# A change to a kernel

A Trainium2 kernel in raw Bass. Each change is traced through the code before it is run; then its result is given, and at the end why.

## The inputs

From the reference program:

~~~python
kernel_name = 'mk_adaln_ffn_d2_seqx_r4_0d8ace'
~~~

The reference program's inputs, by name, type and shape:

~~~text
x: float32 [128, 64, 1024]
itok_B_0_15: int32 [128]
itok_B_6_15: int32 [128]
L0_cond_weights: float32 [16, 64, 64]
L0_ffn_W_base: float32 [1024, 1024]
L0_ffn_b_base: float32 [1024]
L0_ffn_W_router: float32 [8, 1024]
L0_ffn_A: float32 [8, 16, 1024]
L0_ffn_B: float32 [8, 1024, 16]
L1_cond_base_weight: float32 [1024, 1024]
L1_cond_base_bias: float32 [1024]
L1_cond_lora_A_w: float32 [32, 16, 1024]
L1_cond_lora_B_w: float32 [32, 1024, 16]
L1_ffn_weight: float32 [1024, 1024]
L1_ffn_bias: float32 [1024]
L1_ffn_input_scale: float32 [1]
L1_ffn_weight_scale: float32 [1]
~~~

## The kernel

This version passes the check below. Parts that the changes do not touch are left out, as marked.

~~~python
from contextlib import ExitStack
import numpy as np
import concourse.bass as bass
from concourse import mybir
F32 = mybir.dt.float32
F32R = mybir.dt.float32r
BF16 = mybir.dt.bfloat16
U32 = mybir.dt.uint32
I32 = mybir.dt.int32
ALU = mybir.AluOpType
ACT = mybir.ActivationFunctionType
AXIS = mybir.AxisListType
P = 128
BATCH, CH, D = 128, 64, 1024
TILES = BATCH * CH // P
PER_TILE = P // CH
KC = D // P
HALF = 512
EXPERTS, RANK = 8, 16
# ... lines 20 to 22 left out
LR = PER_TILE * RANK
# ... lines 24 to 26 left out
G0_COL = (0, 256, 640)
# ... lines 28 to 51 stand in the diff
    with ExitStack() as whole:
        def sb(name, shape, dt, stack=whole):
            return stack.enter_context(nc.sbuf_tensor(name, shape, dt))
        def sem(name):
            return whole.enter_context(nc.semaphore(name))
        bank_g = whole.enter_context(nc.psum_tensor("bank_g", [P, 3, 512], F32))
# ... lines 58 to 64 stand in the diff
        w1l_k = w1l[:, :].rearrange("p (k n) -> p k n", k=KC)
        wq = sb("wq", [P, KC, D], BF16)
        ident = sb("ident", [P, P], F32)
        ident_b = sb("ident_b", [P, P], BF16)
        slot_mask = sb("slot_mask", [P, LR], F32)
        ids0_sb = sb("ids0_sb", [1, BATCH], I32)
        ids1_sb = sb("ids1_sb", [1, BATCH], I32)
        s_in_sb = sb("s_in_sb", [P, 1], F32)
        s_w_sb = sb("s_w_sb", [P, 1], F32)
        inv_in = sb("inv_in", [P, 1], F32)
# ... lines 75 to 80 stand in the diff
        raw = sb("raw", [P, 2, HALF], F32)
        a_raw = raw[:, :, :].rearrange("p b (j c) -> p b j c", j=PER_TILE)
        s_ids = sem("s_ids")
        s_const = sem("s_const")
        s_ident = sem("s_ident")
# ... lines 86 to 88 left out
        with ExitStack() as p1:
            w0h = sb("w0h", [P, KC, W0_COLS], F32R, p1)
# ... lines 91 to 105 stand in the diff
            top_sum = sb("top_sum", [P, 1], F32, p1)
            top_inv = sb("top_inv", [P, 1], F32, p1)
            expo = sb("expo", [P, EXPERTS], F32, p1)
            probs = sb("probs", [P, 2 * EXPERTS], F32, p1)
# ... lines 110 to 141 left out
            hwtl_done = sem("hwtl_done")
# ... lines 143 to 148 stand in the diff
            pool_lo = sem("pool_lo")
# ... lines 150 to 167 left out
            def pool_places(n):
                kind, u, v = pool_units[n]
                if kind == "A":
                    src = a1[4 * u:4 * u + 4].rearrange("i p c -> p i c")
                    to = [a1_dram[4 * u:4 * u + 4, :, s * P:(s + 1) * P].rearrange("i p c -> p i c") for s in range(2)]
                elif kind == "B":
                    src = b1[u * P:(u + 1) * P, v * HALF:(v + 1) * HALF]
                    to = [b1_dram[u * P:(u + 1) * P, s, v * HALF:(v + 1) * HALF] for s in range(2)]
                else:
                    cols = slice(G1_AT[v], G1_AT[v] + G1_BASE[v])
                    src = w1t[u * P:(u + 1) * P, G1_COL[v]:G1_COL[v] + G1_BASE[v]]
                    return src, G1_BASE[v], w1h_k[:, u, cols], w1l_k[:, u, cols], None
                cols = slice(n * HALF, (n + 1) * HALF)
# ... lines 181 to 188 stand in the diff
            h_masked = sb("h_masked", [P, LR], F32, p2)
            h_stack = sb("h_stack", [P, STACK], F32, p2)
            ht = sb("ht", [STACK, P], F32R, p2)
            val = sb("val", [P, D], F32, p2)
# ... lines 193 to 195 left out
            rq = sb("rq", [P, D], BF16, p2)
            rqt = sb("rqt", [P, D], BF16, p2)
# ... lines 198 to 201 left out
            x1_loaded = [sem(f"x1_loaded{b}") for b in range(2)]
# ... lines 203 to 206 left out
            bias_loaded = sem("bias_loaded")
# ... lines 208 to 213 stand in the diff
            stack_done = sem("stack_done")
            ht_ps = sem("ht_ps")
            ht_done = sem("ht_done")
# ... lines 217 to 220 left out
            shifted_done = sem("shifted_done")
# ... lines 222 to 233 stand in the diff
                sp.dma_start(ids0_sb[:, :], ids0.rearrange("(a n) -> a n", a=1)).then_inc(s_ids, 16)
                sp.dma_start(xbuf[:, 0, :], x_t[0]).then_inc(x_loaded[0], 16)
                sp.wait_ge(s_ids, 16)
                sp.wait_ge(wbd_zeroed, 1)
                def load_cond(t, b):
                    for j in range(PER_TILE):
                        which = sp.value_load(ids0_sb[0:1, bass.ds(PER_TILE * t + j, 1)], min_val=0, max_val=15)
                        rows = slice(j * CH, (j + 1) * CH)
                        sp.dma_start(wbd[rows, b, rows],
                                     wc[bass.ds(which, 1)].rearrange("a c d -> (a c) d")).then_inc(wc_loaded[b], 16)
                load_cond(0, 0)
                for n, unit in enumerate(w0_units):
# ... lines 246 to 249 left out
                    if n == KC - 1:
# ... lines 251 to 253 left out
                        sp.dma_start(xbuf[:, 1, :], x_t[1]).then_inc(x_loaded[1], 16)
                        load_cond(1, 1)
                sp.dma_start(ids1_sb[:, :], ids1.rearrange("(a n) -> a n", a=1)).then_inc(s_ids, 16)
                def load_pool_piece(n):
# ... lines 258 to 264 stand in the diff
                    load_wq_piece(n)
                def feed(t):
                    for n in pool_pieces(t):
                        sp.wait_ge(pool_lo, n + 1)
                        kind = pool_units[n][0]
                        _, _, hi, lo, to = pool_places(n)
                        if to:
                            for dram, part in zip(to, (hi.bitcast(F32), lo.bitcast(F32))):
                                if kind == "A":
                                    part = part.rearrange("p (i c) -> p i c", i=4)
                                sp.dma_start(dram, part).then_inc(split_stored, 16)
# ... lines 276 to 299 stand in the diff
                def load_a(which, b, j):
                    sp.dma_start(a_raw[:, b, j, :], a1_dram[bass.ds(which, 1)].rearrange("a p c -> (a p) c"))\
                      .then_inc(a_loaded[b], 16)
                def load_b(which, b, j):
                    for s, part in enumerate((0, 0, 1)):
                        row = s * LR + j * RANK
                        sp.dma_start(b_stack[b][row:row + RANK, :].bitcast(F32),
                                     b1_ids[bass.ds(which, 1), :, part, :].rearrange("a r n -> (a r) n"))\
                          .then_inc(b_loaded[b], 16)
                sp.wait_ge(s_ids, 32)
                sp.wait_ge(split_stored, 32 * tables)
# ... lines 311 to 359 stand in the diff
            def _(pool):
                pool.memset(wbd[:, :, :], 0.0).then_inc(wbd_zeroed, 1)
                pool.memset(ones[:, :], 1.0).then_inc(ones_set, 1)
                pool.memset(ident[:, :], 0.0).then_inc(s_ident, 1)
                pool.memset(ident_b[:, :], 0.0).then_inc(s_ident, 1)
                pool.wait_ge(s_ident, 2)
                for m in (ident, ident_b):
                    pool.affine_select(out=m[:, :], in_=m[:, :], compare_op=ALU.not_equal, fill=1.0, base=0,
                                       pattern=[[-1, P]], channel_multiplier=1).then_inc(s_ident, 1)
                pool.wait_ge(b_base_loaded, 16)
                def add_bias(t, b):
                    pool.wait_ge(st_ps[1], t + 1)
                    pool.tensor_tensor(xbuf[:, b, :], xbuf[:, b, :], b_base_sb[:, :], ALU.add).then_inc(xb_done, 1)
                def split(n):
# ... lines 374 to 378 left out
                    pool.tensor_scalar(hi, piece, 1.0, None, ALU.mult).then_inc(pool_hi, 1)
                    pool.wait_ge(pool_hi, n + 1)
                    pool.tensor_tensor(lo, piece, hi, ALU.subtract).then_inc(pool_lo, 1)
# ... lines 382 to 385 left out
                with pool.Fori(PREP_TILES, TILES - 1, 2) as i:
# ... lines 387 to 424 stand in the diff
                    for h in range(2):
                        act.wait_ge(st_ps[h], t + 1)
                        act.activation(st_h[:, h * HALF:(h + 1) * HALF], bank_t[:, h, :], ACT.Copy)\
                           .then_inc(hi_done[h], 1)
# ... lines 429 to 435 left out
                def tile(t, more):
                    act.wait_ge(negmax_done, t + 1)
                    act.activation(expo[:, :], bank_g[:, 0, ER:ER + EXPERTS], ACT.Exp, bias=negmax[:, :],
                                   accum_out=esum[:, :]).then_inc(exp_done, 1)
                    act.wait_ge(hwt_ps, t + 1)
                    act.activation(hwt_h[:, :], bank_m[:, 0:P], ACT.Copy).then_inc(hwth_done, 1)
                    if more:
                        st_hi(t + 1)
                tile(0, True)
                tile(1, True)
                with act.Fori(2, TILES - 3, 2) as i:
# ... lines 447 to 482 stand in the diff
                dve.memset(to_replace[:, :], -1.0).then_inc(replace_done, 1)
                dve.memset(slot_mask[:, :], 0.0).then_inc(mask_set, 1)
                dve.wait_ge(mask_set, 1)
                for j in range(PER_TILE):
                    dve.memset(slot_mask[j * CH:(j + 1) * CH, j * RANK:(j + 1) * RANK], 1.0).then_inc(mask_set, 1)
                def st_lo(t, h):
                    half = slice(h * HALF, (h + 1) * HALF)
                    dve.wait_ge(hi_done[h], t + 1)
                    dve.tensor_tensor(st_l[:, half], bank_t[:, h, :], st_h[:, half], ALU.subtract)\
                       .then_inc(lo_done[h], 1)
                for n, unit in enumerate(w0_units):
# ... lines 494 to 498 left out
                    else:
                        dve.tensor_tensor(lo, piece, hi, ALU.subtract).then_inc(w0_lo, 1)
# ... lines 501 to 506 left out
                dve.tensor_tensor(s_out[:, :], s_in_sb[:, :], s_w_sb[:, :], ALU.mult).then_inc(s_scale, 1)
                dve.wait_ge(s_scale, 3)
# ... lines 509 to 515 stand in the diff
                    dve.wait_ge(wq_step, base + 1)
                    dve.tensor_scalar(power.bitcast(U32), val.bitcast(U32), 0x7F800000, None, ALU.bitwise_and)\
                       .then_inc(wq_step, 1)
                    dve.wait_ge(wq_step, base + 2)
                    dve.tensor_scalar(power, power, MIN_NORMAL, ROUND_C, ALU.max, ALU.mult).then_inc(wq_step, 1)
                    dve.wait_ge(wq_step, base + 3)
                    dve.tensor_tensor(val, val, power, ALU.add).then_inc(wq_step, 1)
                    dve.wait_ge(wq_step, base + 4)
                    dve.tensor_tensor(to, val, power, ALU.subtract).then_inc(wq_step, 1)
                    dve.wait_ge(wq_step, base + 5)
# ... lines 526 to 532 stand in the diff
                       .then_inc(negmax_done, 1)
# ... lines 534 to 551 left out
                    dve.tensor_tensor(top_probs[:, :], probs[:, 0:EXPERTS], without_top[:, 0:EXPERTS],
                                      ALU.subtract).then_inc(top_done, 1)
# ... lines 554 to 556 left out
                    dve.scalar_tensor_tensor(hw[:, :].rearrange("p (e r) -> p e r", r=RANK),
                                             bank_g[:, 0, 0:ER].rearrange("p (e r) -> p e r", r=RANK),
                                             top_inv[:, :], gate, ALU.mult, ALU.mult).then_inc(hw_done, 1)
                    for u in wq_units[0:1]:
# ... lines 561 to 569 stand in the diff
                    for g in range(3):
                        dve.wait_ge(acc_ps[g], n)
                        width = G0_WIDTH[g] - G0_OUT[g]
# ... lines 573 to 585 stand in the diff
                    dve.tensor_scalar(power[:, :].bitcast(U32), val[:, :].bitcast(U32), 0x7F800000, None,
# ... lines 587 to 596 left out
                    dve.tensor_scalar(nan_or_0[:, :], rounded[:, :], OVERFLOW_C, 0.0, ALU.mult, ALU.mult)\
# ... lines 598 to 603 stand in the diff
                        half = slice(h * HALF, (h + 1) * HALF)
# ... lines 605 to 615 stand in the diff
                        last = dve.tensor_copy(h_stack[:, s * LR:(s + 1) * LR].bitcast(F32R), h_masked[:, :])
                    last.then_inc(h_hi_done, 1)
                    dve.wait_ge(h_hi_done, n)
                    dve.tensor_tensor(h_stack[:, LR:2 * LR], h_masked[:, :], h_stack[:, 0:LR], ALU.subtract)\
                       .then_inc(stack_done, 1)
# ... lines 621 to 632 stand in the diff
                tile(0, 0, 0, True)
                tile(1, 1, 1, True)
                with dve.Fori(2, TILES - 3, 2) as i:
                    tile(i, 0, 2, True)
                    tile(i + 1, 1, 2, True)
# ... lines 638 to 643 stand in the diff
            def _(pe):
                def cond(t, b, loads):
                    pe.wait_ge(x_loaded[b], 16 * loads)
                    pe.wait_ge(wc_loaded[b], 32 * loads)
                    for k in range(KC):
                        cols = slice((k % 4) * P, (k % 4 + 1) * P)
                        last = pe.matmul(bank_t[:, k // 4, cols], xbuf[:, b, k * P:(k + 1) * P], wbd[:, b, :],
# ... lines 651 to 653 left out
                def bank(g, n):
                    cols = slice(G0_START[g], G0_START[g] + G0_WIDTH[g])
                    to = bank_g[:, g, 0:G0_WIDTH[g]]
                    for k in range(KC):
                        if g == 0 and k == KC // 2:
                            pe.wait_ge(lo_done[1], n)
                        rows = slice(k * P, (k + 1) * P)
                        pe.matmul(to, st_h[:, rows], w0h[:, k, cols], start=(k == 0), stop=False)
                        pe.matmul(to, st_h[:, rows], w0l[:, k, cols], start=False, stop=False)
                        last = pe.matmul(to, st_l[:, rows], w0h[:, k, cols], start=False, stop=(k == KC - 1))
                    return last
                def tile(t, b, loads, prior, more):
                    n = t + 1
                    pe.wait_ge(lo_done[0], n)
                    for g in range(3):
                        if prior:
                            pe.wait_ge(x1_done[g], t)
                        else:
                            pe.wait_ge(w0_lo, w0_need[g])
                        last = bank(g, n)
                        if g == 0:
                            last.then_inc(h_ps, 1)
# ... lines 676 to 685 stand in the diff
                        cols = slice(G0_COL[g], G0_COL[g] + G0_WIDTH[g] - G0_OUT[g])
                        pe.matmul(to, hwt_h[:, :], b0h[:, cols], start=False, stop=False, skip_group_check=True)
# ... lines 688 to 703 stand in the diff
                tile(1, 1, 2, True, True)
                with pe.Fori(2, TILES - 3, 2) as i:
                    half = pe.snap(i // 2)
                    tile(i, 0, half + 1, True, True)
# ... lines 708 to 718 stand in the diff
                            pe.wait_ge(lo_done[1], TILES + n)
                        rows = slice(k * P, (k + 1) * P)
                        pe.matmul(to, st_h[:, rows], w1h_k[:, k, cols], start=(k == 0), stop=False)
# ... lines 722 to 741 stand in the diff
                    for g in range(3):
                        if lag:
# ... lines 744 to 781 stand in the diff
           L0_ffn_A, L0_ffn_B, L1_cond_base_weight, L1_cond_base_bias, L1_cond_lora_A_w, L1_cond_lora_B_w,
# ... lines 783 to 813 left out
~~~

## The check

Each version is built for the chip and then run in the instruction-level simulator with its race detector on. The run must end, and the outputs must be finite and agree with the reference within bounds. A version can fail by a data race, a semaphore race, a deadlock, NaN or inf, wrong values, a read of memory that it has not written, or a refusal by the build. The simulator fills memory that was never written with NaN and refuses most reads of bytes that still belong to an earlier tile.

## Change 1, to the kernel above

~~~diff
--- before.py
+++ after.py
@@ -28,24 +28,27 @@
 W0_COLS = ER + EXPERTS + D
 G1_BASE = (320, 352, 352)
 G1_COL = (0, 320, 672)
-G1_AT = (LR, 2 * LR + 320, 2 * LR + 320 + 352)
-W1_COLS = 2 * LR + D
+G1_AT = tuple(LR + c for c in G1_COL)
+W1_COLS = LR + D
 STACK = 3 * LR + 2
 ROUND_C = 1.5 * 2.0 ** 20
 MIN_NORMAL = 2.0 ** -6
 OVERFLOW_C = float(np.float32(2.0 ** 127 / 235.0))
 PREP_TILES = 14
-WQ_TILES = range(2, 10)
+WQ_TILES = range(2, 13)
+WQ_A_TILE = 3
+WQ_COLS = 256
+WQ_PIECES = D * D // P // WQ_COLS
 WQ_STEPS = 7
 POOL_PIECES_A_TILE = 3
-def row_of(t):
-    return t - 2 if t >= 2 else TILES - 2 + t
 def wq_pieces(t):
-    return [2 * WQ_TILES.index(t) + u for u in range(2)] if t in WQ_TILES else []
+    first = WQ_A_TILE * (t - WQ_TILES[0])
+    return range(first, min(first + WQ_A_TILE, WQ_PIECES)) if t in WQ_TILES else ()
 def build(nc, x, ids0, ids1, wc, m0, b0, b_base, w1t, base_bias, a1, b1, wf, bias2, s_in, s_w, out):
     x_t = x.rearrange("b c t -> (b c) t").rearrange("(n p) t -> n p t", p=P)
     out_t = out.rearrange("b c t -> (b c) t").rearrange("(n p) t -> n p t", p=P)
     x1_dram = nc.dram_tensor("x1_scratch", (TILES, P, D), F32, kind="Internal").ap()
+    x1t_dram = nc.dram_tensor("x1t_scratch", (TILES, P, D), F32, kind="Internal").ap()
     a1_dram = nc.dram_tensor("a1_split", (LORAS, P, 2 * KC * RANK), F32, kind="Internal").ap()
     b1_dram = nc.dram_tensor("b1_split", (LORAS * RANK, 2, D), F32, kind="Internal").ap()
     b1_ids = b1_dram.rearrange("(i r) s n -> i r s n", r=RANK)
@@ -58,7 +61,6 @@
         bank_t = whole.enter_context(nc.psum_tensor("bank_t", [P, 2, 512], F32))
         bank_f = whole.enter_context(nc.psum_tensor("bank_f", [P, 2, 512], F32))
         bank_m = whole.enter_context(nc.psum_tensor("bank_m", [P, 512], F32))
-        rq_ps = bank_m[:, :].bitcast(BF16)
         w1h = sb("w1h", [P, KC * W1_COLS], F32R)
         w1l = sb("w1l", [P, KC * W1_COLS], F32R)
         w1h_k = w1h[:, :].rearrange("p (k n) -> p k n", k=KC)
@@ -75,6 +77,7 @@
         inv_w = sb("inv_w", [P, 1], F32)
         s_out = sb("s_out", [P, 1], F32)
         ones = sb("ones", [P, 1], F32)
+        xbuf = sb("xbuf", [P, 2, D], F32)
         x1buf = sb("x1buf", [P, 2, D], F32)
         st_h = sb("st_h", [P, D], F32R)
         st_l = sb("st_l", [P, D], F32R)
@@ -91,15 +94,15 @@
             w0l = sb("w0l", [P, KC, W0_COLS], F32R, p1)
             b0h = sb("b0h", [P, D], F32R, p1)
             b0l = sb("b0l", [P, D], F32R, p1)
-            xbuf = sb("xbuf", [P, 2, D], F32, p1)
+            x1_blocks = sb("x1_blocks", [P, D], F32, p1)
             wbd = sb("wbd", [P, 2, P], F32, p1)
             b_base_sb = sb("b_base_sb", [P, D], F32, p1)
             hw = sb("hw", [P, ER], F32, p1)
             hwt_h = sb("hwt_h", [P, P], F32R, p1)
             hwt_l = sb("hwt_l", [P, P], F32R, p1)
-            wq_val = sb("wq_val", [P, 2, HALF], F32, p1)
-            wq_pow = sb("wq_pow", [P, HALF], F32, p1)
-            wq_nan = wq_pow[:, :].bitcast(BF16)[:, 0:HALF]
+            wq_val = sb("wq_val", [P, 2, WQ_COLS], F32, p1)
+            wq_pow = sb("wq_pow", [P, WQ_COLS], F32, p1)
+            wq_nan = wq_pow[:, :].bitcast(BF16)[:, 0:WQ_COLS]
             negmax = sb("negmax", [P, 1], F32, p1)
             esum = sb("esum", [P, 1], F32, p1)
             rsum = sb("rsum", [P, 1], F32, p1)
@@ -143,6 +146,8 @@
             acc_ps = [sem(f"acc_ps{g}") for g in range(3)]
             xb_done = sem("xb_done")
             x1_done = [sem(f"x1_done{g}") for g in range(3)]
+            blocks_done = sem("blocks_done")
+            blocks_stored = sem("blocks_stored")
             x1_stored = [sem(f"x1_stored{b}") for b in range(2)]
             pool_loaded = [sem(f"pool_loaded{b}") for b in range(2)]
             pool_hi = sem("pool_hi")
@@ -181,8 +186,9 @@
                 return src, HALF, w1h[:, cols], w1l[:, cols], to
             def pool_pieces(t):
                 return range(POOL_PIECES_A_TILE * t, min(POOL_PIECES_A_TILE * (t + 1), len(pool_units)))
-            def wq_cols(u):
-                return slice((u % 2) * HALF, (u % 2 + 1) * HALF)
+            def wq_place(u):
+                per = D // WQ_COLS
+                return u // per, slice(u % per * WQ_COLS, (u % per + 1) * WQ_COLS)
         with ExitStack() as p2:
             obuf = sb("obuf", [P, 2, D], F32, p2)
             b_stack = [sb(f"b_stack{b}", [STACK, D], F32R, p2) for b in range(2)]
@@ -208,6 +214,9 @@
             bias_split = sem("bias_split")
             bias_rows = sem("bias_rows")
             h1_ps = sem("h1_ps")
+            turned_loaded = [sem(f"turned_loaded{b}") for b in range(2)]
+            main_done = sem("main_done")
+            rq_blocks_done = sem("rq_blocks_done")
             masked_done = sem("masked_done")
             h_hi_done = sem("h_hi_done")
             h_ones = sem("h_ones")
@@ -222,12 +231,23 @@
             rounded_done = sem("rounded_done")
             nan_done = sem("nan_done")
             rq_done = sem("rq_done")
-            rqt_ps = sem("rqt_ps")
-            rqt_done = sem("rqt_done")
+            rqt_done = [sem(f"rqt_done{e}") for e in range(2)]
             f_ps = [sem(f"f_ps{h}") for h in range(2)]
             x1b_done = sem("x1b_done")
             out_done = [sem(f"out_done{h}") for h in range(2)]
             out_stored = [sem(f"out_stored{b}") for b in range(2)]
+            rq_blocks = sb("rq_blocks", [P, D], BF16, p2)
+            def turned(operand, h):
+                return operand[:, h * HALF:(h + 1) * HALF].rearrange("p (k a j) -> p k a j", k=KC // 2, a=4)
+            def in_blocks(tile, h):
+                ordered = tile.rearrange("p (a k j) -> p k a j", a=4, k=KC)
+                return ordered[:, h * KC // 2:(h + 1) * KC // 2]
+            moves = [[(a, q) for a in part for q in range(4)] for part in ((0,), (1, 2, 3))]
+            def rq_blocks_at(a, q):
+                cols = slice(q * D // 4, (q + 1) * D // 4)
+                return rq_blocks[32 * a:32 * a + 32, cols].rearrange("p (k j) -> p k j", k=KC)
+            def rqt_at(a, q):
+                return rqt[32 * q:32 * q + 32, :].rearrange("p (k n) -> p k n", k=KC)[:, :, 32 * a:32 * a + 32]
         with nc.Block() as block:
             @block.sync
             def _(sp):
@@ -258,7 +278,8 @@
                     src, width, _, _, _ = pool_places(n)
                     sp.dma_start(raw[:, n % 2, 0:width], src).then_inc(pool_loaded[n % 2], 16)
                 def load_wq_piece(u):
-                    sp.dma_start(wq_val[:, u % 2, :], wf[u // 2 * P:(u // 2 + 1) * P, wq_cols(u)])\
+                    k, cols = wq_place(u)
+                    sp.dma_start(wq_val[:, u % 2, :], wf[k * P:(k + 1) * P, cols])\
                       .then_inc(wq_loaded[u % 2], 16)
                 for n in range(2):
                     load_pool_piece(n)
@@ -276,24 +297,33 @@
                         if n + 2 < len(pool_units):
                             load_pool_piece(n + 2)
                     for u in wq_pieces(t):
-                        if u + 2 < 2 * KC:
+                        if u + 2 < WQ_PIECES:
                             sp.wait_ge(wq_step, WQ_STEPS * (u + 1))
                             load_wq_piece(u + 2)
-                def tile(t, b):
+                def tile(t, b, more):
                     sp.wait_ge(x1_done[2], t + 1)
                     sp.dma_start(x1_dram[bass.ds(t, 1)].rearrange("a p n -> (a p) n"),
                                  x1buf[:, b, :]).then_inc(x1_stored[b], 16)
-                    sp.dma_start(xbuf[:, b, :], x_t[bass.ds(t + 2, 1)].rearrange("a p n -> (a p) n"))\
-                      .then_inc(x_loaded[b], 16)
-                    load_cond(t + 2, b)
+                    if more:
+                        sp.dma_start(xbuf[:, b, :], x_t[bass.ds(t + 2, 1)].rearrange("a p n -> (a p) n"))\
+                          .then_inc(x_loaded[b], 16)
+                        load_cond(t + 2, b)
+                    sp.wait_ge(blocks_done, t + 1)
+                    to = x1t_dram[bass.ds(t, 1)].rearrange("o (q i) (a m) -> a (o i) q m", i=32, a=4)
+                    for a in range(4):
+                        sp.dma_start(to[a], x1_blocks[32 * a:32 * a + 32, :].rearrange("i (q m) -> i q m", q=4))\
+                          .then_inc(blocks_stored, 16)
                 for t in range(PREP_TILES):
                     feed(t)
-                    tile(t, t % 2)
+                    tile(t, t % 2, True)
                 with sp.Fori(PREP_TILES, TILES - 3, 2) as i:
-                    tile(i, 0)
-                    tile(i + 1, 1)
-                def load_x1(row, b):
-                    sp.dma_start(x1buf[:, b, :], x1_dram[bass.ds(row, 1)].rearrange("a p n -> (a p) n"))\
+                    tile(i, 0, True)
+                    tile(i + 1, 1, True)
+                def load_turned(t, b):
+                    sp.dma_start(xbuf[:, b, :], x1t_dram[bass.ds(t, 1)].rearrange("a p n -> (a p) n"))\
+                      .then_inc(turned_loaded[b], 16)
+                def load_x1(t, b):
+                    sp.dma_start(x1buf[:, b, :], x1_dram[bass.ds(t, 1)].rearrange("a p n -> (a p) n"))\
                       .then_inc(x1_loaded[b], 16)
                 def adapter(row, j):
                     return sp.value_load(ids1_sb[0:1, bass.ds(PER_TILE * row + j, 1)], min_val=0, max_val=LORAS - 1)
@@ -311,49 +341,56 @@
                 sp.wait_ge(pool_lo, len(pool_units))
                 for t in range(2):
                     for j in range(PER_TILE):
-                        load_a(adapter(row_of(t), j), t, j)
-                sp.wait_ge(x1_done[2], TILES)
+                        load_a(adapter(t, j), t, j)
+                tile(TILES - 2, 0, False)
+                sp.wait_ge(x1_stored[0], 16 * (TILES // 2))
+                sp.wait_ge(blocks_stored, 64 * (TILES - 1))
+                load_turned(0, 0)
+                load_x1(0, 0)
+                tile(TILES - 1, 1, False)
                 sp.dma_start(bias_raw[:, :], base_bias.rearrange("(a n) -> a n", a=1)).then_inc(bias_loaded, 16)
+                load_turned(1, 1)
                 for j in range(PER_TILE):
-                    load_b(adapter(row_of(0), j), 0, j)
+                    load_b(adapter(0, j), 0, j)
+                sp.wait_ge(x1_stored[1], 16 * (TILES // 2))
+                sp.wait_ge(blocks_stored, 64 * TILES)
                 sp.dma_start(bias2_sb[:, :], bias2.partition_broadcast(P)).then_inc(bias2_loaded, 16)
-                for b in range(2):
-                    sp.wait_ge(x1_stored[b], 16 * (TILES // 2 - 1))
+                load_x1(1, 1)
                 sp.wait_ge(bias_split, 2)
                 for b in range(2):
                     for s, part in enumerate((bias_h, bias_l)):
                         sp.dma_start(b_stack[b][3 * LR + s:3 * LR + s + 1, :].bitcast(F32),
                                      part[:, :].bitcast(F32)).then_inc(bias_rows, 16)
-                def store_out(t, b, row):
+                def store_out(t, b):
                     sp.wait_ge(out_done[1], t + 1)
-                    sp.dma_start(out_t[bass.ds(row, 1)].rearrange("a p n -> (a p) n"), obuf[:, b, :])\
+                    sp.dma_start(out_t[bass.ds(t, 1)].rearrange("a p n -> (a p) n"), obuf[:, b, :])\
                       .then_inc(out_stored[b], 16)
-                def tile(t, b, adapters, stored):
-                    if adapters is not None:
-                        first = isinstance(t, int) and t == 0
+                def tile(t, b, first, lag, more):
+                    if more >= 1:
                         if not first:
                             sp.wait_ge(r_ps[2], t)
                             sp.wait_ge(slot_done, t)
                         for j in range(PER_TILE):
-                            which = adapter(adapters, j)
+                            which = adapter(t + 1, j)
                             if not first:
                                 load_a(which, 1 - b, j)
                             load_b(which, 1 - b, j)
-                    if stored is not None:
-                        store_out(t - 2, b, stored)
-                    if adapters is not None and (not isinstance(t, int) or t < TILES - 2):
-                        sp.wait_ge(h1_ps, t + 1)
+                    if lag:
+                        store_out(t - 2, b)
+                    if more == 2:
+                        sp.wait_ge(lo_done[1], TILES + t + 1)
                         sp.wait_ge(x1b_done, t + 1)
-                        load_x1(t, b)
-                for t in range(4):
-                    tile(t, t % 2, row_of(t + 1), row_of(t - 2) if t >= 2 else None)
-                with sp.Fori(4, TILES - 3, 2) as i:
-                    tile(i, 0, i - 1, i - 4)
-                    tile(i + 1, 1, i, i - 3)
-                tile(TILES - 2, 0, row_of(TILES - 1), row_of(TILES - 4))
-                tile(TILES - 1, 1, None, row_of(TILES - 3))
-                store_out(TILES - 2, 0, row_of(TILES - 2))
-                store_out(TILES - 1, 1, row_of(TILES - 1))
+                        load_turned(t + 2, b)
+                        load_x1(t + 2, b)
+                tile(0, 0, True, False, 2)
+                tile(1, 1, False, False, 2)
+                with sp.Fori(2, TILES - 3, 2) as i:
+                    tile(i, 0, False, True, 2)
+                    tile(i + 1, 1, False, True, 2)
+                tile(TILES - 2, 0, False, True, 1)
+                tile(TILES - 1, 1, False, True, 0)
+                store_out(TILES - 2, 0)
+                store_out(TILES - 1, 1)
                 for b in range(2):
                     sp.wait_ge(out_stored[b], 16 * TILES // 2)
             @block.gpsimd
@@ -387,38 +424,36 @@
                     add_bias(i, 0)
                     add_bias(i + 1, 1)
                 one = ones[:, :].unsqueeze(2)
-                def fill_slot(t, b, loads, lag):
+                def fill_slot(t, b, loads):
                     pool.wait_ge(a_loaded[b], 32 * loads)
-                    if lag:
-                        pool.wait_ge(h1_ps, t - 1)
-                    at = b * (LR + G1_BASE[0])
+                    if not (isinstance(t, int) and t == 0):
+                        pool.wait_ge(h1_ps, t)
                     for s, w in enumerate((w1h_k, w1l_k)):
-                        to = w[:, :, at:at + LR].rearrange("p k (j r) -> p j k r", j=PER_TILE)
+                        to = w[:, :, 0:LR].rearrange("p k (j r) -> p j k r", j=PER_TILE)
                         for j in range(PER_TILE):
                             part = a_raw[:, b, j, s * P:(s + 1) * P].rearrange("p (k r) -> p k r", r=RANK)
                             last = pool.tensor_tensor(to[:, j], part, one.to_broadcast([P, KC, RANK]), ALU.mult)
                     last.then_inc(slot_done, 1)
                 pool.wait_ge(ones_set, 1)
-                fill_slot(0, 0, 1, False)
+                fill_slot(0, 0, 1)
                 pool.wait_ge(x1_done[2], TILES)
                 pool.memset(h_stack[:, :], 1.0).then_inc(h_ones, 1)
                 pool.wait_ge(bias2_loaded, 16)
-                def tile(t, b, x1_loads, a_loads, stored, lag):
-                    if x1_loads is not None:
-                        pool.wait_ge(x1_loaded[b], 16 * x1_loads)
+                def tile(t, b, x1_loads, a_loads, stored):
+                    pool.wait_ge(x1_loaded[b], 16 * x1_loads)
                     if stored is not None:
                         pool.wait_ge(out_stored[b], stored)
                     pool.tensor_tensor(obuf[:, b, :], x1buf[:, b, :], bias2_sb[:, :], ALU.add).then_inc(x1b_done, 1)
                     if a_loads is not None:
-                        fill_slot(t + 1, 1 - b, a_loads, lag)
-                tile(0, 0, None, 1, None, False)
-                tile(1, 1, None, 2, None, True)
+                        fill_slot(t + 1, 1 - b, a_loads)
+                tile(0, 0, 1, 1, None)
+                tile(1, 1, 1, 2, None)
                 with pool.Fori(2, TILES - 3, 2) as i:
                     half = pool.snap(i // 2)
-                    tile(i, 0, half, half + 1, 8 * i, True)
-                    tile(i + 1, 1, half, half + 2, 8 * i, True)
-                tile(TILES - 2, 0, TILES // 2 - 1, TILES // 2, 8 * (TILES - 2), True)
-                tile(TILES - 1, 1, TILES // 2 - 1, None, 8 * (TILES - 2), True)
+                    tile(i, 0, half + 1, half + 1, 8 * i)
+                    tile(i + 1, 1, half + 1, half + 2, 8 * i)
+                tile(TILES - 2, 0, TILES // 2, TILES // 2, 8 * (TILES - 2))
+                tile(TILES - 1, 1, TILES // 2, None, 8 * (TILES - 2))
             @block.scalar
             def _(act):
                 def st_hi(t):
@@ -447,36 +482,46 @@
                     tile(i, True)
                     tile(i + 1, True)
                 tile(TILES - 2, True)
-                tile(TILES - 1, True)
+                tile(TILES - 1, False)
+                def turned_hi(t, b, loads):
+                    act.wait_ge(turned_loaded[b], 16 * loads)
+                    act.wait_ge(main_done, t + 1)
+                    for h in range(2):
+                        act.activation(turned(st_h[:, :], h), in_blocks(xbuf[:, b, :], h), ACT.Copy)\
+                           .then_inc(hi_done[h], 1)
+                turned_hi(0, 0, 1)
                 act.wait_ge(x1_done[2], TILES)
                 act.wait_ge(bias_loaded, 16)
                 act.activation(bias_h[:, :], bias_raw[:, :], ACT.Copy).then_inc(bias_split, 1)
-                def rq_out(t):
-                    act.wait_ge(rqt_ps, t + 1)
-                    act.activation(rqt[:, :], rq_ps, ACT.Copy).then_inc(rqt_done, 1)
-                def tile(t, b, lag, more):
+                def turn_rq(t):
+                    act.wait_ge(rq_blocks_done, t + 1)
+                    for a, q in moves[0]:
+                        last = act.activation(rqt_at(a, q), rq_blocks_at(a, q), ACT.Copy)
+                    last.then_inc(rqt_done[0], 1)
+                def tile(t, b, lag, loads):
                     act.wait_ge(ht_ps, t + 1)
-                    act.activation(ht[:, :], bank_f[0:STACK, 0, 0:P], ACT.Copy).then_inc(ht_done, 1)
+                    act.activation(ht[:, :], bank_t[0:STACK, 0, 0:P], ACT.Copy).then_inc(ht_done, 1)
                     if lag:
-                        rq_out(t - 1)
-                    if more:
-                        st_hi(TILES + t + 1)
+                        turn_rq(t - 1)
+                    if loads is not None:
+                        turned_hi(t + 1, 1 - b, loads)
                     if lag:
                         act.wait_ge(rounded_done, t)
                     for g in range(3):
                         act.wait_ge(r_ps[g], t + 1)
-                        at = LR if g == 0 and b == 0 else 0
+                        at = LR if g == 0 else 0
                         act.activation(val[:, G1_COL[g]:G1_COL[g] + G1_BASE[g]],
                                        bank_g[:, g, at:at + G1_BASE[g]], ACT.Copy, scale=inv_in[:, :])\
                            .then_inc(val_done[g], 1)
-                tile(0, 0, False, True)
-                tile(1, 1, True, True)
+                tile(0, 0, False, 1)
+                tile(1, 1, True, 2)
                 with act.Fori(2, TILES - 3, 2) as i:
-                    tile(i, 0, True, True)
-                    tile(i + 1, 1, True, True)
-                tile(TILES - 2, 0, True, True)
-                tile(TILES - 1, 1, True, False)
-                rq_out(TILES - 1)
+                    half = act.snap(i // 2)
+                    tile(i, 0, True, half + 1)
+                    tile(i + 1, 1, True, half + 2)
+                tile(TILES - 2, 0, True, TILES // 2)
+                tile(TILES - 1, 1, True, None)
+                turn_rq(TILES - 1)
             @block.vector
             def _(dve):
                 dve.memset(probs[:, :], -1.0).then_inc(probs_done, 1)
@@ -509,7 +554,8 @@
                 def quantize_weight(u):
                     val = wq_val[:, u % 2, :]
                     power = wq_pow[:, :]
-                    to = wq[:, u // 2, wq_cols(u)]
+                    k, cols = wq_place(u)
+                    to = wq[:, k, cols]
                     base = WQ_STEPS * u
                     dve.wait_ge(wq_loaded[u % 2], 16 * (u // 2 + 1))
                     dve.tensor_scalar(val, val, inv_w[:, :], None, ALU.mult).then_inc(wq_step, 1)
@@ -526,7 +572,7 @@
                     dve.tensor_scalar(wq_nan, to, OVERFLOW_C, 0.0, ALU.mult, ALU.mult).then_inc(wq_step, 1)
                     dve.wait_ge(wq_step, base + 6)
                     dve.tensor_tensor(to, to, wq_nan, ALU.add).then_inc(wq_step, 1)
-                def tile(t, b, stored, wq_units=()):
+                def tile(t, b, stored, blocks, more, wq_units=()):
                     n = t + 1
                     dve.wait_ge(h_ps, n)
                     dve.tensor_reduce(negmax[:, :], bank_g[:, 0, ER:ER + EXPERTS], AXIS.X, ALU.max, negate=True)\
@@ -561,9 +607,10 @@
                         quantize_weight(u)
                     dve.wait_ge(hwth_done, n)
                     dve.tensor_tensor(hwt_l[:, :], bank_m[:, 0:P], hwt_h[:, :], ALU.subtract).then_inc(hwtl_done, 1)
-                    for u in wq_units[1:2]:
+                    for u in wq_units[1:]:
                         quantize_weight(u)
-                    st_lo(n, 0)
+                    if more:
+                        st_lo(n, 0)
                     dve.wait_ge(xb_done, n)
                     if stored is not None:
                         dve.wait_ge(x1_stored[b], stored)
@@ -573,13 +620,20 @@
                         cols = slice(G0_COL[g], G0_COL[g] + width)
                         dve.tensor_tensor(x1buf[:, b, cols], bank_g[:, g, G0_OUT[g]:G0_WIDTH[g]],
                                           xbuf[:, b, cols], ALU.add).then_inc(x1_done[g], 1)
-                        if g == 0:
+                        if g == 0 and more:
                             st_lo(n, 1)
+                    dve.wait_ge(x1_done[2], n)
+                    if blocks is not None:
+                        dve.wait_ge(blocks_stored, blocks)
+                    dve.transpose(x1_blocks[:, :].rearrange("p (q k j) -> p k q j", q=4, k=KC),
+                                  x1buf[:, b, :].rearrange("p (k q j) -> p k q j", q=4, k=KC)).then_inc(blocks_done, 1)
                 for t in range(PREP_TILES):
-                    tile(t, t % 2, 16 * (t // 2) if t >= 2 else None, wq_pieces(t))
-                with dve.Fori(PREP_TILES, TILES - 1, 2) as i:
-                    tile(i, 0, 8 * i)
-                    tile(i + 1, 1, 8 * i)
+                    tile(t, t % 2, 16 * (t // 2) if t >= 2 else None, 64 * t if t else None, True, wq_pieces(t))
+                with dve.Fori(PREP_TILES, TILES - 3, 2) as i:
+                    tile(i, 0, 8 * i, 64 * i, True)
+                    tile(i + 1, 1, 8 * i, 64 * (i + 1), True)
+                tile(TILES - 2, 0, 8 * (TILES - 2), 64 * (TILES - 2), True)
+                tile(TILES - 1, 1, 8 * (TILES - 2), 64 * (TILES - 1), False)
                 def quantize(t):
                     n = t + 1
                     dve.wait_ge(val_done[2], n)
@@ -598,6 +652,20 @@
                        .then_inc(nan_done, 1)
                     dve.wait_ge(nan_done, n)
                     dve.tensor_tensor(rq[:, :], rounded[:, :], nan_or_0[:, :], ALU.add).then_inc(rq_done, 1)
+                def turn_rq(t):
+                    dve.wait_ge(rq_done, t + 1)
+                    dve.transpose(rq_blocks[:, :].rearrange("p (q k j) -> p k q j", q=4, k=KC),
+                                  rq[:, :].rearrange("p (k q j) -> p k q j", q=4, k=KC)).then_inc(rq_blocks_done, 1)
+                    dve.wait_ge(rq_blocks_done, t + 1)
+                    for a, q in moves[1]:
+                        last = dve.tensor_copy(rqt_at(a, q), rq_blocks_at(a, q))
+                    last.then_inc(rqt_done[1], 1)
+                def turned_lo(t, b):
+                    for h in range(2):
+                        dve.wait_ge(hi_done[h], TILES + t + 1)
+                        last = dve.tensor_tensor(turned(st_l[:, :], h), in_blocks(xbuf[:, b, :], h),
+                                                 turned(st_h[:, :], h), ALU.subtract)
+                        last.then_inc(lo_done[h], 1)
                 def finish(t, b):
                     dve.wait_ge(x1b_done, t + 1)
                     for h in range(2):
@@ -605,11 +673,10 @@
                         dve.wait_ge(f_ps[h], t + 1)
                         dve.scalar_tensor_tensor(obuf[:, b, half], bank_f[:, h, :], s_out[:, :],
                                                  obuf[:, b, half], ALU.mult, ALU.add).then_inc(out_done[h], 1)
-                def stack_h(t, b):
+                def stack_h(t):
                     n = t + 1
-                    at = 0 if b == 0 else G1_BASE[0]
                     dve.wait_ge(h1_ps, n)
-                    dve.tensor_tensor(h_masked[:, :], bank_g[:, 0, at:at + LR], slot_mask[:, :], ALU.mult)\
+                    dve.tensor_tensor(h_masked[:, :], bank_g[:, 0, 0:LR], slot_mask[:, :], ALU.mult)\
                        .then_inc(masked_done, 1)
                     dve.wait_ge(masked_done, n)
                     for s in (0, 2):
@@ -621,12 +688,14 @@
                 def tile(t, b, lag, more):
                     if lag >= 1:
                         quantize(t - 1)
+                    stack_h(t)
+                    if lag >= 1:
+                        turn_rq(t - 1)
                     if lag >= 2:
                         finish(t - 2, b)
-                    stack_h(t, b)
                     if more:
-                        st_lo(TILES + t + 1, 0)
-                        st_lo(TILES + t + 1, 1)
+                        turned_lo(t + 1, 1 - b)
+                turned_lo(0, 0)
                 dve.wait_ge(bias_split, 1)
                 dve.tensor_tensor(bias_l[:, :], bias_raw[:, :], bias_h[:, :], ALU.subtract).then_inc(bias_split, 1)
                 dve.wait_ge(h_ones, 1)
@@ -638,6 +707,7 @@
                 tile(TILES - 2, 0, 2, True)
                 tile(TILES - 1, 1, 2, False)
                 quantize(TILES - 1)
+                turn_rq(TILES - 1)
                 finish(TILES - 2, 0)
                 finish(TILES - 1, 1)
             @block.tensor
@@ -676,10 +746,10 @@
                         if g == 1:
                             pe.wait_ge(hw_done, n)
                             pe.transpose(bank_m[:, 0:P], hw[:, :], ident[:, :]).then_inc(hwt_ps, 1)
+                        if g == 2 and not more:
+                            last.then_inc(main_done, 1)
                     if more:
                         cond(n, 1 - b, loads)
-                    else:
-                        transpose_x(0, 0, None)
                     pe.wait_ge(hwtl_done, n)
                     for g in range(3):
                         to = bank_g[:, g, G0_OUT[g]:G0_WIDTH[g]]
@@ -688,16 +758,6 @@
                         pe.matmul(to, hwt_h[:, :], b0l[:, cols], start=False, stop=False, skip_group_check=True)
                         pe.matmul(to, hwt_l[:, :], b0h[:, cols], start=False, stop=True, skip_group_check=True)\
                           .then_inc(acc_ps[g], 1)
-                def transpose_x(t, b, loads):
-                    if loads is not None:
-                        pe.wait_ge(x1_loaded[b], 16 * loads)
-                    else:
-                        pe.wait_ge(x1_done[2], TILES - 1 + t)
-                    for k in range(KC):
-                        cols = slice((k % 4) * P, (k % 4 + 1) * P)
-                        last = pe.transpose(bank_t[:, k // 4, cols], x1buf[:, b, k * P:(k + 1) * P], ident[:, :])
-                        if k % 4 == 3:
-                            last.then_inc(st_ps[k // 4], 1)
                 pe.wait_ge(s_ident, 4)
                 cond(0, 0, 1)
                 tile(0, 0, 1, False, True)
@@ -708,11 +768,8 @@
                     tile(i + 1, 1, half + 2, True, True)
                 tile(TILES - 2, 0, TILES // 2, True, True)
                 tile(TILES - 1, 1, None, True, False)
-                def bank(g, b, n):
-                    if g == 0:
-                        cols = slice(b * LR, b * LR + LR + G1_BASE[0])
-                    else:
-                        cols = slice(G1_AT[g], G1_AT[g] + G1_BASE[g])
+                def bank(g, n):
+                    cols = slice(G1_AT[g] - (LR if g == 0 else 0), G1_AT[g] + G1_BASE[g])
                     to = bank_g[:, g, 0:cols.stop - cols.start]
                     for k in range(KC):
                         if g == 0 and k == KC // 2:
@@ -722,20 +779,15 @@
                         pe.matmul(to, st_h[:, rows], w1l_k[:, k, cols], start=False, stop=False)
                         last = pe.matmul(to, st_l[:, rows], w1h_k[:, k, cols], start=False, stop=(k == KC - 1))
                     return last
-                def transpose_rq(t):
-                    pe.wait_ge(rq_done, t + 1)
-                    for k in range(KC):
-                        rows = slice(k * P, (k + 1) * P)
-                        last = pe.transpose(rq_ps[:, rows], rq[:, rows], ident_b[:, :])
-                    last.then_inc(rqt_ps, 1)
                 def ffn(t):
-                    pe.wait_ge(rqt_done, t + 1)
+                    for e in range(2):
+                        pe.wait_ge(rqt_done[e], t + 1)
                     for h in range(2):
                         for k in range(KC):
                             last = pe.matmul(bank_f[:, h, :], rqt[:, k * P:(k + 1) * P],
                                              wq[:, k, h * HALF:(h + 1) * HALF], start=(k == 0), stop=(k == KC - 1))
                         last.then_inc(f_ps[h], 1)
-                def tile(t, b, loads, x1_loads, lag, more):
+                def tile(t, b, loads, lag):
                     n = t + 1
                     pe.wait_ge(lo_done[0], TILES + n)
                     pe.wait_ge(slot_done, n)
@@ -744,38 +796,35 @@
                             pe.wait_ge(val_done[g], t)
                         else:
                             pe.wait_ge(x1_done[g], TILES)
-                        last = bank(g, b, n)
+                        last = bank(g, n)
                         if g == 0:
                             last.then_inc(h1_ps, 1)
                         if g == 1:
-                            if lag == 2:
-                                pe.wait_ge(out_done[1], t - 1)
                             pe.wait_ge(stack_done, n)
-                            pe.transpose(bank_f[0:STACK, 0, 0:P], h_stack[:, :], ident[:, :]).then_inc(ht_ps, 1)
-                            if lag:
-                                transpose_rq(t - 1)
-                    if more:
-                        transpose_x(n, 1 - b, x1_loads)
+                            pe.transpose(bank_t[0:STACK, 0, 0:P], h_stack[:, :], ident[:, :]).then_inc(ht_ps, 1)
+                        if g == 2:
+                            last.then_inc(main_done, 1)
                     if not lag:
                         pe.wait_ge(bias_rows, 64)
                     pe.wait_ge(b_loaded[b], 96 * loads)
                     pe.wait_ge(ht_done, n)
                     for g in range(3):
-                        at = LR if g == 0 and b == 0 else 0
+                        at = LR if g == 0 else 0
                         pe.matmul(bank_g[:, g, at:at + G1_BASE[g]], ht[:, :],
                                   b_stack[b][:, G1_COL[g]:G1_COL[g] + G1_BASE[g]],
                                   start=False, stop=True, skip_group_check=True).then_inc(r_ps[g], 1)
+                    if lag == 2:
+                        pe.wait_ge(out_done[1], t - 1)
                     if lag:
                         ffn(t - 1)
-                tile(0, 0, 1, None, 0, True)
-                tile(1, 1, 1, 1, 1, True)
+                tile(0, 0, 1, 0)
+                tile(1, 1, 1, 1)
                 with pe.Fori(2, TILES - 3, 2) as i:
                     half = pe.snap(i // 2)
-                    tile(i, 0, half + 1, half, 2, True)
-                    tile(i + 1, 1, half + 1, half + 1, 2, True)
-                tile(TILES - 2, 0, TILES // 2, TILES // 2 - 1, 2, True)
-                tile(TILES - 1, 1, TILES // 2, None, 2, False)
-                transpose_rq(TILES - 1)
+                    tile(i, 0, half + 1, 2)
+                    tile(i + 1, 1, half + 1, 2)
+                tile(TILES - 2, 0, TILES // 2, 2)
+                tile(TILES - 1, 1, TILES // 2, 2)
                 pe.wait_ge(out_done[1], TILES - 1)
                 ffn(TILES - 1)
 def kernel(x, itok_B_0_15, itok_B_6_15, L0_cond_weights, L0_ffn_W_base, L0_ffn_b_base, L0_ffn_W_router,
~~~

### Trace

1. Hunks in diff order.
 - Constants: one LR slot in `w1h/w1l` (W1_COLS = 32+1024), 32 `wq` pieces of 256 columns over tiles 2..12, new `x1t_dram`.
 - `rq_ps` is gone. `xbuf` moves to the whole-kernel stack. `x1_blocks` is new in p1 and `rq_blocks` in p2. `wq_val/wq_pow` shrink.
 - New semaphores: `blocks_done`, `blocks_stored`, `turned_loaded`, `main_done`, `rq_blocks_done`, `rqt_done[2]`.
 - SP: stores transposed x1 blocks, keeps tiles TILES-2 and TILES-1 outside its loop, loads turned x1, and no longer permutes rows.
 - Pool: one slot, gated by `h1_ps`.
 - ACT: `turned_hi`, and `turn_rq` with 4 copies.
 - DVE: transposes x1 and rq, makes 12 copies into `rqt`, runs `turned_lo`, and moves `stack_h` before `finish`.
 - PE: no x or rq transposes; `ht` goes through `bank_t`; `ffn` waits for both `rqt_done`.

2. Is the x1 layout right? The DVE block transpose gives x1_blocks[32a+j, 256q+32k+i] = x1[32a+i, 128k+32q+j]; the Trainium skill's Vector page says this engine transposes 32×32 blocks only, which is what is used. The four stores put that at x1t[32q+j, 256a+32k+i]. `in_blocks` reads column 256a+32k+i and `turned` writes 128k+32a+i. So st[32q+j, 128k+n] = x1[n, 128k+32q+j], the transpose that PE needs. The rearrange `(o i)` merges a size-1 dim; how the builder treats it is not printed.

3. Is the rq layout right? rq_blocks has the same form. `rq_blocks_at(a,q)` takes partitions 32a and columns 256q; `rqt_at(a,q)` writes partitions 32q and columns 128k+32a. That is the transpose. `moves` covers a=0 on ACT and a=1..3 on DVE, 16 blocks in all, with starts on multiples of 32 and bf16 in SBUF. Values are sound.

4. `x1_blocks` reuse. DVE tile t waits `blocks_stored` 64t. Tiles 0..t-1 have issued exactly 4·16·t, and tile t's own stores wait for `blocks_done` t+1, so the count is the full total and no later DMA can fill it. In the loop i=14 waits 896 and i+1 waits 960; tile 62 waits 3968 and tile 63 waits 4032. Clean.

5. Phase change, TILES=64. SP `tile(62,0,False)` waits `x1_done[2]` 63, then `blocks_done` 63, so xbuf[0] and x1buf[0] are no longer read by DVE. `x1_stored[0]` 512 ends the store. `load_turned(0,0)` and `load_x1(0,0)` follow. Slot 1 follows `tile(63,1,False)`, with `x1_stored[1]` 512 before `load_x1(1,1)`. x1t tile 0 and tile 1 were stored long before, by `blocks_stored` 4032; the last rows come after `blocks_stored` 4096. Closed by those waits.

6. `st_h/st_l` reuse. Phase 0's last tile adds 1 to `main_done`; phase 1 tile t takes it to t+2. `turned_hi(t+1)` waits t+2, so the mains of tile t are over. `hi_done` stands at 64 after phase 0, since `tile(TILES - 1, False)` on ACT adds none, and `turned_lo(0)` waits 65. `lo_done` also stands at 64, and PE waits 65. The counts agree.

7. p2 over p1 memory. `w0h` and `w0l` occupy 2·37120 bytes at the start of p1. The early phase-1 writes (`turned_hi(0)`, `turned_lo(0)`, both turned loads) go only to whole-stack buffers. `load_b`, `bias_raw`, `h_stack` and `bias2_sb` come after `x1_done[2]` 64, when the `w0` reads are finished. p1 shrinks by 7 KiB while the whole stack grows by about 6 KiB, so there is no space concern on that side.

8. Slots and PSUM. `fill_slot(t)` waits `h1_ps` t, after bank 0 of tile t-1, and only bank 0 reads columns 0..31. `bank_t` gets `ht` after `lo_done[1]` (waited halfway through bank 0), and the next tile's write comes after `ht_done`. `bank_f` is rewritten after `out_done[1]` t-1, which is `finish(t-2)`. All ordered.

9. Deadlock look, middle tile t=10. DVE: `quantize(9)` needs val of 9; `stack_h(10)` needs bank 0; `turn_rq(9)`; `finish(8)` needs `ffn(8)` from PE tile 9; `turned_lo(11)` needs ACT `turned_hi(11)`, which needs `main_done` 12 from PE tile 10's bank 2, which needs only `stack_done` 11. No cycle.

10. `wq` pieces: tile 2 takes 0..2 and tile 12 takes 30..31. `base` runs to 217, and step waits of 7(u+1) match. Fine.

11. `rq_blocks` reuse: does DVE overwrite it while ACT still reads a=0? `turn_rq(t)` on DVE follows `quantize(t)`, which waits `val_done[2]` t+1. ACT raises that after its own `turn_rq(t-1)` in a strict FIFO queue. Closed by `val_done[2]`.

12. `rqt` reuse in the loop: its reader is PE `ffn(t-2)`, at the end of PE tile t-1. In tile t, ACT writes `rqt` after `ht_ps` t+1 and DVE writes it after `stack_h(t)`, which waits `h1_ps` t+1. Both are raised by PE instructions issued after `ffn(t-2)`, and the Trainium skill's Tensor page says matmuls finish in program order. So the loop trips are safe, but only through those tile-t gates.

13. The last use has no tile 64 to supply a gate. PE `tile(63)` issues the `r_ps` matmuls, then `out_done[1]` 62, then `ffn(62)`, which reads `rqt`. ACT's last `turn_rq(63)` waits only `rq_blocks_done` 64. DVE's last lines are `quantize(TILES - 1)`, `turn_rq(TILES - 1)`, `finish(TILES - 2, 0)`, `finish(TILES - 1, 1)`. `quantize(63)` waits `val_done[2]` 64, which comes from `r_ps[2]` 64, raised before `ffn(62)`. `turn_rq(63)` waits `rq_done` 64 and its own `rq_blocks_done`, then copies into `rqt`.

14. Could another wait cover it? The wait that proves `ffn(62)` ended is `f_ps[h]` 63, and DVE meets it in `finish(62)`, after the copies. `finish(61)`, done earlier, proves only `f_ps` 62, which is `ffn(61)`. The removed `transpose_rq(TILES - 1)` used to stand on PE after `ffn(62)`, and ACT waited on its `rqt_ps`; that link is gone. `quantize`'s middle lines are left out; the printed steps wait only on DVE/ACT progress. So the 12 DVE copies and 4 ACT copies of tile 63 write `rqt` with nothing ordering them after PE's reads for tile 62. In time `ffn(62)` probably ends first, so values may be right, but the order is not enforced.

15. Weighing: layouts, counts, phase change and banks hold. The one fault is the write-after-read on `rqt` at the tail, present in the synchronization on every schedule. The forecast is a data race reported between the final `turn_rq` copies and `ffn(TILES - 2)`; the remaining doubt is whether an unseen line of `quantize` waits on PE, and the builder's view of the rearranges.

Verdict before the run: it fails with a data race (chance of passing: 13 in 100).

### Result

The version failed with a data race.

~~~text
RaceCondition: Single-core race (core 0)
WRITE(rqt) without proper synchronization with prior op READ(rqt) which is PE instruction #11625, but this WRITE is only synchronized with PE instructions through #11616.
Prior Instruction I-4680 :  PE Matmult out=[dt.float32@bank_f_set+512:[[1024, 128], [1, 512]]] in=[dt.bfloat16@wq_set+512:[[8192, 128], [1, 512]], dt.bfloat16@rqt_set:[[1024, 128], [1, 128]]] start_tensor_calc=True stop_tensor_calc=False tile_size=(128, 128) tile_position=(0, 0) 
Current Instruction I-3416 : DVE TensorCopy wait:S[rq_blocks_done]>=64 out=[dt.bfloat16@rqt_set+32:[[1024, 32], [128, 8], [1, 32]]] in=[dt.bfloat16@rq_blocks_set+32768:[[1024, 32], [1, 256]]] 
~~~

## Trying a fix

Steps 13 and 14 found this. PE #11625 is `ffn(62)`'s `h=1`, `k=0` read of `rqt`; DVE's write is the `a=1`, `q=0` copy, ordered only through #11616, the last `r_ps[2]` matmul. Both DVE and ACT copies need `f_ps` 63, which moving `finish(62)` supplies.

~~~diff
--- before.py
+++ after.py
@@ -708,6 +708,6 @@
                 tile(TILES - 1, 1, 2, False)
                 quantize(TILES - 1)
+                finish(TILES - 2, 0)
                 turn_rq(TILES - 1)
-                finish(TILES - 2, 0)
                 finish(TILES - 1, 1)
             @block.tensor
~~~

`finish(62)` waits both `f_ps` at 63, so DVE's copies follow `ffn(62)`. ACT inherits this through `rq_blocks_done` 64, raised after it. There is no cycle: `ffn(62)` needs `rqt_done` 63 and `out_done[1]` 62, both supplied during DVE tile 63. PE's `out_done[1]` 63 wait precedes `ffn(63)` as before. No count or space changes; a second hidden fault is the main risk. Chance of passing: 88 in 100.

The patched version passed the check.

The patched version passes, so the reported race is gone and no fault showed behind it; it was not run on a chip. The patch cures the fault. It gives up the freedom to transpose tile 63's `rq` before `ffn(62)` ends. An `f_ps[1]` wait just before the final copies, on DVE and on ACT, would keep that. In the forecast, `rqt_done` 63 is not all DVE's: ACT raises `rqt_done[0]`.

## Why change 1 failed

The rule is that a write must be ordered after an earlier read of the same bytes on another engine, by a wait of its own or through a chain of waits; the architecture page of the Trainium skill says engines synchronize only through semaphores. Before the change, `transpose_rq(TILES - 1)` stood on PE behind the earlier `ffn`, and ACT, then the only writer of `rqt`, waited for its `rqt_ps`. On a chip the same accesses are unordered too; whether its timing would corrupt data was not tried.

The trace in hindsight. Steps 12 to 14 decided it.

Step 9 is too narrow in "needs only `stack_done` 11": before bank 2 PE also waits `val_done[2]` 10, which `quantize(9)` has already met, so its finding of no cycle stands. Step 14 left the middle of `quantize` open; the message settles that doubt. The patched version settles the rearrange doubt for the builder and simulator.

To carry over. When a step that other engines waited on is removed, find what now orders each later write of a buffer after its last read, in the calls after the last loop trip too: a buffer's reuse may have been ordered only by the next tile's waits, which the tail does not have.
